# A change to a kernel

A Trainium2 kernel in raw Bass. Each change is traced through the code before it is run; then its result is given, and at the end why.

## The inputs

From the reference program:

~~~python
kernel_name = 'mk_sandwich_d1_jaxref_r8_2a0493'
~~~

The reference program's inputs, by name, type and shape:

~~~text
L0_attn_x: float32 [4, 512, 256]
L0_attn_Wq: float32 [2048, 256]
L0_attn_Wkv: float32 [256, 256]
L0_attn_Wkvh: float32 [32, 256]
L0_attn_Wg: float32 [32, 256]
L0_attn_Wout: float32 [256, 2048]
L0_ffn_router: float32 [256, 8]
L0_ffn_w_up_gate: float32 [8, 256, 352]
L0_ffn_w_down: float32 [8, 176, 256]
L0_ffn_shared_w_up_gate: float32 [256, 1408]
L0_ffn_shared_w_down: float32 [704, 256]
~~~

## The kernel

This version passes the check below. Parts that the changes do not touch are left out, as marked.

~~~python
from contextlib import ExitStack
import numpy as np
import concourse.bass as bass
from concourse import mybir
F32 = mybir.dt.float32
F32R = mybir.dt.float32r
BF16 = mybir.dt.bfloat16
U32 = mybir.dt.uint32
ALU = mybir.AluOpType
ACT = mybir.ActivationFunctionType
AX = mybir.AxisListType
P = 128
# ... lines 13 to 23 left out
def decoder_layer(nc, x, wq, w0, wout, cos_t, sin_t, ident, causal, before, iota8,
                  router, w_up, w_dn, sw_up, sw_dn, out, dims):
    B, SEQ, H, D, E, NE, NS, CAP, HID, SHID = dims
    T = B * SEQ
    TILES = T // P
    TPB = SEQ // P
    EO = E // P
# ... lines 31 to 38 left out
    SH = 3
    PART = [SH * P, NS * SHID - SH * P]
    SHW = [[min(P, w - i * P) for i in range(SH)] for w in PART]
# ... lines 42 to 58 left out
    xg_dram = nc.dram_tensor("slot_inputs", [NE * CAP, E], F32).ap()
    yg_dram = nc.dram_tensor("slot_outputs", [NE * CAP, E], F32).ap()
    x_v = x.rearrange("(b t p) e -> b p t e", p=P, t=TPB)
    out_v = out.rearrange("(b t p) e -> b p t e", p=P, t=TPB)
    with ExitStack() as ctx:
        def sem(name):
            return ctx.enter_context(nc.semaphore(name))
        ps = [ctx.enter_context(nc.psum_tensor(f"ps{i}", [P, 512], F32)) for i in range(8)]
# ... lines 67 to 71 left out
        KB = 1024
        SLAB = 207 * KB
        ctx.enter_context(nc.sbuf_tensor("slab", [P, SLAB // 4], F32))
        def place(name, at, shape, dt=F32):
            return nc.alloc_sbuf_tensor_at(name, [P] + list(shape), dt, offset=slab0 + at)
        X_AT, XT_HI, XT_LO, Y_AT = 0, 16 * KB, 32 * KB, 48 * KB
        R1 = 64 * KB
        R2 = R1 + 40 * KB
        PT_AT = R2 + 72 * KB
        ROPE = PT_AT + 10 * KB
        SW0 = ROPE + 4 * KB
        small_at = [SW0 + EO * 2 * PART[0] * 4]
        def small(name, shape, dt=F32):
            size = int(np.prod(shape)) * (2 if dt == BF16 else 4)
            at = small_at[0]
            small_at[0] += -(-size // 32) * 32
            assert small_at[0] <= SLAB
            return place(name, at, shape, dt)
        x_sb = place("x_sb", X_AT, [TILES, E])
        xt_hi = place("xt_hi", XT_HI, [EO, T], F32R)
        xt_lo = place("xt_lo", XT_LO, [EO, T], F32R)
# ... lines 93 to 118 left out
        rope_sb = place("rope_sb", ROPE, [2 * SEQ])
# ... lines 120 to 123 left out
        f_t, fcum_t, kvh_t, hc_t = (
            place(n, R2 + 8 * KB + k * 2 * KB, [SEQ])[:, :] for k, n in enumerate(("f_t", "fcum_t", "kvh_t", "hc_t")))
# ... lines 126 to 134 left out
        after = [R1 + 20 * KB]
# ... lines 136 to 140 left out
        oh, pos_sb, pos_oh = routing("oh", [2, TILES, NE]), routing("pos_sb", [TILES, NE]), routing("pos_oh", [2, TILES, NE])
# ... lines 142 to 146 left out
        def split_view(n, at=0):
# ... lines 148 to 151 left out
        at = R2
        sdn_sb = place("sdn_sb", at, [2, SH, E])
        at += 2 * SH * E * 4
# ... lines 155 to 162 left out
        at = R2 + 32 * KB
        s_hid = place("s_hid", at, [2, SH, SEQ])
        hid, hid2, sg, sg2 = (place(n, at + k * 2 * HC * 4, [2, HC]) for k, n in enumerate(("hid", "hid2", "sg", "sg2")))
        at += 2 * SH * SEQ * 4
        s_sg = place("s_sg", at, [SH, SEQ])
        at += SH * SEQ * 4
        yo = place("yo", at, [ST, E])[:, :, :]
        at += ST * E * 4
        LO = 64
        hid_hi, hid2_both, hid_lo = (place(n, at + k * CAP * 4, [CAP], F32R) for k, n in enumerate(("hid_hi", "hid2_both", "hid_lo")))
        at += 3 * CAP * 4
        dn_hi, dn2_both, dn_lo, dn2_lo = (place(n, at + k * E * 4, [E], F32R)[:, :]
                                          for k, n in enumerate(("dn_hi", "dn2_both", "dn_lo", "dn2_lo")))
# ... lines 176 to 182 stand in the diff
        id_f = small("id_f", [P])
        causal_row = small("causal_row", [SEQ])
        zeros = small("zeros", [E])
        vcol = small("vcol", [TPB, B * H])
        stats = small("stats", [TILES, 6])
        mv = small("mv", [TILES, 2])
        eps_sb = small("eps_sb", [1])
        std, rstd, shift, var_eps = (small(n, [TILES]) for n in ("std", "rstd", "shift", "var_eps"))
        neg_half = small("neg_half", [TPB])
        neg_mean = small("neg_mean", [TILES])
# ... lines 193 to 199 stand in the diff
        chosen, counts = ([small(f"{n}{g}", [NE, w], BF16) for g, w in enumerate(group_w)] for n in ("chosen", "counts"))
        same_expert = small("same_expert", [NE, group_w[0]], BF16)
        same_expert2 = small("same_expert2", [NE, group_w[1]], BF16)
        gap, egap, den = (small(n, [TILES]) for n in ("gap", "egap", "den"))
        cw, pos, keep = (small(n, [2, TILES]) for n in ("cw", "pos", "keep"))
        at_in, at_out = (small(n, [2, TILES], U32) for n in ("at_in", "at_out"))
# ... lines 206 to 212 left out
        w0_hi_ready, w0_split, rt_hi_ready, consts_made = (
            sem("w0_hi_ready"), sem("w0_split"), sem("rt_hi_ready"), sem("consts_made"))
# ... lines 215 to 232 left out
        proj_psum, y_taken = sem("proj_psum"), sem("y_taken")
        y_n_ready, x2_ready = sem("y_n_ready"), sem("x2_ready")
        xt2_psum, xt2_hi, xt2_lo = sem("xt2_psum"), sem("xt2_hi"), sem("xt2_lo")
        var2_ready, rstd2_ready, std2_ready, shift_ready = (
            sem("var2_ready"), sem("rstd2_ready"), sem("std2_ready"), sem("shift_ready"))
        xn2_ready, out_normed = sem("xn2_ready"), sem("out_normed")
        zeros_made, slots_cleared = sem("zeros_made"), sem("slots_cleared")
# ... lines 240 to 247 stand in the diff
        scattered = sem("scattered")
        xg_in, up_in, dn_in = ([sem(f"{n}{r}") for r in range(2)] for n in ("xg_in", "up_in", "dn_in"))
        up_hi_ready, up_ready = sem("up_hi_ready"), sem("up_ready")
        xg_psum, xg_hi_ready, xg_ready = sem("xg_psum"), sem("xg_hi_ready"), sem("xg_ready")
        gu_psum, silu_ready, gu_free = sem("gu_psum"), sem("silu_ready"), sem("gu_free")
# ... lines 253 to 260 left out
        def tok(b):
            return slice(b * SEQ, (b + 1) * SEQ)
# ... lines 263 to 281 left out
        def xg_src(bank):
            return ps[2][:, 0:EO * P].rearrange("p (o n) -> p o n", o=EO) if bank == 2 else ps[bank][:]
        def xg_dst(buf, o):
            return buf[:, :, XG_W:CAP] if o is None else buf[:, o, 0:XG_W]
        YO_BANKS = [(0, 2), (2, 2), (4, 1)]
        TURN_BANKS = [(4, 5), (6, 3), (7, 4), (6, 7)]
        GATE_BANK, KEY_BANK, VALUE_BANK = [2, 4, 5, 6], [1, 5, 6, 7], [7, 6, 7, 6]
        FACTOR_STEP = 7
# ... lines 290 to 297 stand in the diff
        def sw_cols(part, i):
            g, w = 2 * P * i, SHW[part][i]
            return ((g, g + w), (g + w, g + 2 * w)) if SHG[part][i] == 2 else ((g, g + 2 * w),)
        def sh_products(j, i, n):
            part = j // B
            return part * B * sum(SHG[0]) + j % B * sum(SHG[part]) + sum(SHG[part][:i]) + n
        def three_pass(pe, psum, w_hi, w_lo, m_hi, m_lo):
            for o in range(EO):
                for j, (w, m) in enumerate(((w_hi, m_hi), (w_hi, m_lo), (w_lo, m_hi))):
                    last = pe.matmul(psum, w(o), m(o), start=(o == 0 and j == 0),
                                     stop=(o == EO - 1 and j == 2))
            return last
        block = ctx.enter_context(nc.Block())
        @block.sync
        def _(sp):
            sp.dma_start(x_sb[:, 0:2, :], x_v[0, :, 0:2, :]).then_inc(x_in[0], 16)
            sp.dma_start(w0_raw[:], w0).then_inc(w0_in, 16)
            sp.dma_start(id_f[:], ident).then_inc(id_in, 16)
# ... lines 316 to 319 left out
            sp.dma_start(rt_raw[:], router).then_inc(consts_in, 16)
# ... lines 321 to 411 left out
            with sp.Fori(0, NE // 2 - 1) as pair:
                expert_steps(pair * 2, False)
            expert_steps(NE - 2, True)
# ... lines 415 to 423 left out
        def _(act):
# ... lines 425 to 440 left out
            def head_of(b):
                for o in range(EO):
                    act.wait_ge(xt_psum, b * EO + o + 1)
                    act.copy(xt_hi[:, o, tok(b)], ps[TURN_BANKS[b][o]][:]).then_inc(xt_hi_ready, 1)
            def gates_of(b):
                act.wait_ge(gate_psum, b + 1)
                rows, src = slice(2 * H * b, 2 * H * (b + 1)), ps[GATE_BANK[b]]
                if b:
                    act.copy(kvh_t[rows, :], src[0:2 * H, :])
                    act.copy(f_t[rows, :], src[2 * H:4 * H, :]).then_inc(gate_copied, 1)
# ... lines 451 to 462 left out
            def values_of(b):
                act.wait_ge(v_psum, b + 1)
                act.copy(vp[:, b * TPB:(b + 1) * TPB, :], ps[VALUE_BANK[b]][:]).then_inc(v_ready, 1)
            def head_of_wq(h0, h1):
                act.wait_ge(wq_in[h0 // WCH], 16)
                act.copy(wq_hi[:, h0:h1, :, :].rearrange("p h o d -> p (h o d)"),
                         wq_raw[:, h0:h1, :].rearrange("p h n -> p (h n)")).then_inc(wq_hi_ready, 1)
            def head_of_wo(h):
                act.wait_ge(wo_in[h // WCH], 16)
                act.copy(wo_hi[:, h, :], wo_raw[:, h, :]).then_inc(wo_hi_ready, 1)
            def swap_q(i):
# ... lines 474 to 476 left out
                act.copy(q_sw[0:64, :], ps_qo[64:128, :])
                act.copy(q_sw[64:128, :], ps_qo[0:64, :]).then_inc(q_swapped, 1)
            def exps(i, groups=range(3)):
                for k in groups:
# ... lines 481 to 484 left out
                    for nt in tiles:
                        bank, at = s_slot(nt)
                        w = P * (nt + 1)
                        ins = act.activation(prob[:, i % 2, ROW_AT[nt]:ROW_AT[nt] + w], ps_s[bank][:, at:at + w], ACT.Exp,
# ... lines 489 to 497 left out
            def head_of_keys(i):
# ... lines 499 to 501 left out
                act.copy(k_hi[:, i % 2, :], kh_row[:, i % 2, :]).then_inc(kh_hi_ready, 1)
            def head_of_queries(i):
# ... lines 504 to 506 left out
                act.copy(q_hi[:, i % 2, :], q_sw[:]).then_inc(q_hi_ready, 1)
            def head_of_output(i):
# ... lines 509 to 511 left out
                act.copy(o_hi[:, i % 2, :], o_t[:]).then_inc(o_hi_ready, 1)
# ... lines 513 to 519 left out
            def turned_head(b):
                for o in range(EO):
                    act.wait_ge(xt2_psum, b * EO + o + 1)
                    act.copy(xt_hi[:, o, tok(b)], ps[turn_bank(b, o)][:]).then_inc(xt2_hi, 1)
            def silus(j, tiles=range(SH)):
                for i in tiles:
# ... lines 526 to 536 stand in the diff
                    src = ps[5][:].rearrange("p (m b c) -> p m b c", m=TPB, b=B)[:, :, 1:, H:]
                    act.copy(vcol[:, :, H:].rearrange("p m (b h) -> p m b h", b=B - 1), src).then_inc(vcol_ready, 1)
                else:
                    src = ps[6][:, 0:TPB * 2 * H].rearrange("p (m c) -> p m c", m=TPB)[:, :, H:]
                    act.copy(vcol[:, :, 0:H], src).then_inc(vcol_ready, 1)
# ... lines 542 to 544 left out
            act.copy(w0_hi[:], w0_raw[:]).then_inc(w0_hi_ready, 1)
# ... lines 546 to 604 left out
            turned_head(1)
            x_normed(2)
            turned_head(2)
            def first_sum(j):
                for half in range(2):
# ... lines 610 to 623 stand in the diff
            act.activation(egap[:], gap[:], ACT.Exp).then_inc(egap_ready, 1)
            first_sum(2)
            first_sum(3)
            def expert_head(e):
                for k, (bank, dst) in enumerate(XG_BANKS):
                    act.wait_ge(xg_psum, 3 * e + (k + 1))
                    act.copy(xg_dst(xg_hi, dst), xg_src(bank)).then_inc(xg_hi_ready, 1)
            def expert_steps(e0, last):
                for r in range(2):
# ... lines 633 to 643 left out
                    for k, (t0, n) in enumerate(YO_BANKS):
                        act.wait_ge(yo_psum, 3 * e + (k + 1))
                        act.copy(yo[:, t0:t0 + n, :], ps[6 + k % 2][:, 0:n * E]).then_inc(yo_ready, 1)
            def down_head(e, r):
                act.wait_ge(dn_in[r], 8 * (e - r) + 16)
                act.copy(dn_hi, dn_sb[:, r, 0, :])
                act.copy(dn2_both[0:LO, :], dn_sb[0:LO, r, 1, :])
                act.copy(dn2_both[LO:LO + H2, :], dn_sb[0:H2, r, 1, :]).then_inc(dn_hi_ready, 1)
            act.sem_inc(yo_ready, 3)
            expert_head(0)
            with act.Fori(0, NE // 2 - 1) as pair:
                expert_steps(pair * 2, False)
            expert_steps(NE - 2, True)
            silus(B)
            for n, (t0, t1) in enumerate(LAST_LN):
# ... lines 659 to 667 left out
        def _(pe):
            pe.wait_ge(id_in, 16)
            def turn_x(b):
# ... lines 671 to 677 left out
                for o in range(EO):
                    for t in range(TPB):
                        ins = pe.transpose(ps[TURN_BANKS[b][o]][:, t * P:(t + 1) * P],
                                           xn[:, b % 2, t, o * P:(o + 1) * P], id_f[:])
                    ins.then_inc(xt_psum, 1)
            def project_rows(psum, cols, b):
                return three_pass(pe, psum, lambda o: w0_hi[:, o, cols], lambda o: w0_lo[:, o, cols],
                                  lambda o: xt_hi[:, o, tok(b)], lambda o: xt_lo[:, o, tok(b)])
            def gates(b):
# ... lines 687 to 690 left out
                project_rows(ps[GATE_BANK[b]][:], slice(2 * P, 3 * P), b).then_inc(gate_psum, 1)
            def keys(b):
# ... lines 693 to 695 left out
                project_rows(ps[KEY_BANK[b]][:], slice(0, P), b).then_inc(k_psum, 1)
            def values(b):
                if b == 3:
                    pe.wait_ge(gate_copied, 4)
                for t in range(TPB):
                    ts = slice(b * SEQ + t * P, b * SEQ + (t + 1) * P)
                    ins = three_pass(pe, ps[VALUE_BANK[b]][:, t * P:(t + 1) * P], lambda o: xt_hi[:, o, ts],
                                     lambda o: xt_lo[:, o, ts], lambda o: w0_hi[:, o, P:2 * P], lambda o: w0_lo[:, o, P:2 * P])
                ins.then_inc(v_psum, 1)
            def turn_factors(k):
                pe.wait_ge(hc_ready, k + 1)
                bank, n = (5, 2 * H * B) if k else (6, 2 * H)
                if not k:
                    pe.wait_ge(v_ready, 2)
                for mt in range(TPB):
                    ins = pe.transpose(ps[bank][:, mt * n:(mt + 1) * n], hc_t[0:n, mt * P:(mt + 1) * P], id_f[0:n, 0:n])
                ins.then_inc(vcol_psum, 1)
            def queries(i):
# ... lines 714 to 721 left out
                three_pass(pe, ps_qo[:], lambda o: wq_hi[:, h, o, :], lambda o: wq_lo[:, h, o, :],
                           lambda o: xt_hi[:, o, tok(b)], lambda o: xt_lo[:, o, tok(b)]).then_inc(q_psum, 1)
            def scores(i, groups=range(3)):
# ... lines 725 to 727 left out
                for k in groups:
# ... lines 729 to 731 left out
                    for nt in tiles:
                        bank, at = s_slot(nt)
                        w = P * (nt + 1)
                        qs = slice(nt * P, (nt + 1) * P)
                        passes = ((q_rot, kh),) if i < PLAIN else ((q_hi, k_hi), (q_hi, k_lo), (q_lo, k_hi))
                        for j, (q_, k_) in enumerate(passes):
                            ins = pe.matmul(ps_s[bank][:, at:at + w], q_[:, r, qs], k_[:, r, 0:w],
# ... lines 739 to 741 left out
            def turn_probs(i, groups):
                pe.wait_ge(exp_ready, 3 * i + 3)
                for k in groups:
# ... lines 745 to 752 left out
                    for mt in PT_BANKS[k]:
                        bank, at = pt_slot(mt)
                        for nt in range(mt, NT):
                            src = ROW_AT[nt] + mt * P
                            dst = at + (nt - mt) * P
                            ins = pe.transpose(ps_pt[bank][:, dst:dst + P], prob[:, i % 2, src:src + P], id_f[:])
                    ins.then_inc(pt_psum, 1)
            def weigh_values(i):
# ... lines 761 to 766 left out
                for k, tiles in enumerate(PT_BANKS):
                    pe.wait_ge(pt_rest_ready, 2 * i + k) if k else pe.wait_ge(pt_first_ready, i + 1)
                    for mt in tiles:
                        cols = slice(COL_AT[mt], COL_AT[mt] + SEQ - mt * P)
# ... lines 771 to 773 left out
            def gather_output(i):
                h, b, r = head(i), batch(i), i % 2
                if h == 0 and b:
                    pe.wait_ge(y_taken, 2 * b)
# ... lines 778 to 780 left out
                for j, (w, o_) in enumerate(((wo_hi, o_hi), (wo_lo, o_hi), (wo_hi, o_lo))):
# ... lines 782 to 788 left out
            def turn(b):
# ... lines 790 to 792 left out
                elif b < B - 1:
                    pe.wait_ge(xt2_lo, b * EO)
                for o in range(EO):
                    for t in range(TPB):
                        ins = pe.transpose(ps[turn_bank(b, o)][:, t * P:(t + 1) * P],
# ... lines 798 to 814 stand in the diff
                ts = group_tiles(g)
                dst = ps[TOKEN_BANK[g]][:, POS_AT:POS_AT + (ts.stop - ts.start) * NE]
                pe.matmul(dst, before_b[:], chosen[g][:].rearrange("p e t -> p (e t)"), start=True, stop=False)
                pe.matmul(dst, ones_b[:], counts[g][:].rearrange("p e t -> p (e t)"), start=False, stop=True) \
# ... lines 819 to 869 left out
            def shared_up(j, tiles=range(SH)):
                c = j % B
                sw_hi, sw_lo = sw_hl[j // B]
                for i in tiles:
                    if j % B:
                        pe.wait_ge(s_hid_ready, (j - 1) * SH + i + 1)
                    for k, (a, z) in enumerate(sw_cols(j // B, i)):
                        three_pass(pe, ps[2 * i + k][0:z - a, :], lambda o: sw_hi[:, o, a:z], lambda o: sw_lo[:, o, a:z],
                                   lambda o: xt_hi[:, o, tok(c)], lambda o: xt_lo[:, o, tok(c)]).then_inc(s_psum_g, 1)
            def shared_down(j):
                n = j // B
                pe.wait_ge(s_hid_ready, (j + 1) * SH)
                for half in range(2):
                    if j % B:
                        pe.wait_ge(sy_taken, 2 * j - 1 + half)
                    if j == 2 and half == 1:
                        pe.wait_ge(pos_taken, 2)
                    for q in range(2):
                        t = 2 * half + q
                        for i in range(SH):
                            ins = pe.matmul(ps[6 + half][:, q * E:(q + 1) * E],
# ... lines 891 to 915 stand in the diff
            shared_down(2)
            shared_down(3)
            def turn_slots(e, r):
                pe.wait_ge(xg_in[r], 8 * (e - r) + 16)
                for k in range(EO):
                    for t in range(4):
                        ins = pe.transpose(ps[k][:, t * P:(t + 1) * P], xg[:, r, t, k * P:(k + 1) * P], id_f[:])
                    ins.then_inc(xg_psum, 1)
                for k in range(EO):
                    ins = pe.transpose(ps[2][:, k * P:(k + 1) * P], xg[:, r, 4, k * P:(k + 1) * P], id_f[:])
                ins.then_inc(xg_psum, 1)
            def expert_up(e, r, c):
                m = 2 * e + c
                cs = slice(c * HC, (c + 1) * HC)
                w_hi_, w_lo_ = up_hl[r]
                for k, (a, z) in enumerate(((0, P), (P, 2 * P), (2 * P, UPW))):
# ... lines 932 to 935 left out
                    three_pass(pe, ps[3 + k][0:z - a, 0:HC], lambda o: w_hi_[:, o, a:z], lambda o: w_lo_[:, o, a:z],
                               lambda o: xg_hi[:, o, cs], lambda o: xg_lo[:, o, cs]).then_inc(gu_psum, 1)
            def expert_down(e):
                pe.wait_ge(dn_ready, e + 1)
                for k, (t0, n) in enumerate(YO_BANKS):
# ... lines 941 to 943 left out
                    for q in range(n):
                        ts = slice((t0 + q) * P, (t0 + q + 1) * P)
# ... lines 946 to 963 left out
            pe.wait_ge(s_hid_ready, B * SH)
            turn_slots(0, 0)
            pe.wait_ge(sy_taken, 2 * B)
            with pe.Fori(0, NE // 2 - 1) as pair:
                expert_steps(pair * 2, False)
            expert_steps(NE - 2, True)
            pe.wait_ge(sw_split, 2)
            shared_up(B)
            pe.wait_ge(yo_ready, 3 * NE + 3)
            for j in range(B, 2 * B):
                if j + 1 < 2 * B:
                    shared_up(j + 1)
                shared_down(j)
        @block.vector
        def _(dve):
            count = [0]
            def done(ins):
                count[0] += 1
                ins.then_inc(dve_c, 1)
                dve.wait_ge(dve_c, count[0])
# ... lines 984 to 987 left out
            for m in (same_expert, same_expert2):
                done(dve.memset(m[:], 1.0))
                dve.memset(m[:, :, 0:1], 0.0)
            done(dve.memset(ones_t, 1.0))
            def stats_of_x(b):
                ts = slice(b * TPB, (b + 1) * TPB)
# ... lines 994 to 998 left out
                done(ins)
                for t in range(b * TPB, (b + 1) * TPB):
                    ins = dve.bn_aggr(mv[:, t, :], stats[:, t, :])
                if b:
                    done(ins)
                    dve.tensor_scalar(neg_mean[:, ts], mv[:, ts, 0], -1.0, None, ALU.mult)
                    dve.tensor_scalar(var_eps[:, ts], mv[:, ts, 1], EPS, None, ALU.add).then_inc(var_ready, 1)
                else:
                    ins.then_inc(var_ready, 1)
            def normalize_first():
                dve.wait_ge(std_ready, 1)
                done(dve.reciprocal(rstd[:, 0:TPB], std[:, 0:TPB]))
                for t in range(TPB):
                    dve.tensor_scalar(xn[:, 0, t, :], x_sb[:, t, :], mv[:, t, 0:1], rstd[:, t:t + 1],
                                      ALU.subtract, ALU.mult).then_inc(xn_ready, 1)
            def rest_of(b):
                for o in range(EO):
                    dve.wait_ge(xt_hi_ready, b * EO + o + 1)
                    dve.tensor_tensor(xt_lo[:, o, tok(b)], ps[TURN_BANKS[b][o]][:],
                                      xt_hi[:, o, tok(b)].bitcast(F32), ALU.subtract).then_inc(xt_lo_ready, 1)
# ... lines 1019 to 1024 left out
            def products_of_gates(k):
# ... lines 1026 to 1028 left out
                done(dve.tensor_tensor_scan(fcum_t[0:n, 1:SEQ], f_t[0:n, 0:SEQ - 1], ones_t[0:n, 0:SEQ - 1], 1.0,
                                            ALU.mult, ALU.mult))
            def scaled_gates(k):
                n = 2 * H * B if k else 2 * H
                done(dve.tensor_tensor(kvh_t[0:n, :], kvh_t[0:n, :] if k else ps[GATE_BANK[0]][0:n, :], fcum_t[0:n, :], ALU.mult))
            def sums_of_gates(k):
# ... lines 1035 to 1038 left out
                dve.tensor_tensor_scan(hc_t[0:n, :], ones_t[0:n, :], kvh_t[0:n, :], 0.0, ALU.mult, ALU.add).then_inc(hc_ready, 1)
# ... lines 1040 to 1042 left out
            def maxima(i, groups=range(3)):
                for k in groups:
                    dve.wait_ge(s_psum, 3 * i + (k + 1))
                    for nt in S_BANKS[k]:
                        bank, at = s_slot(nt)
                        s_ = ps_s[bank][:, at:at + P * (nt + 1)]
                        ins = dve.tensor_tensor_reduce(s_, s_, causal_row[:, (NT - 1 - nt) * P:], 1.0, BIG, ALU.add, ALU.min,
                                                       neg_max[:, i % 2, nt:nt + 1])
                    ins.then_inc(max_ready, 1)
            def rest_turned(i):
# ... lines 1053 to 1055 left out
                for k in (1, 2):
                    dve.wait_ge(pt_psum, 3 * i + (k + 1))
                    for mt in PT_BANKS[k]:
                        bank, at = pt_slot(mt)
# ... lines 1060 to 1063 left out
            def rest_of_keys(i):
                dve.wait_ge(kh_hi_ready, i + 1 - PLAIN)
                dve.tensor_tensor(k_lo[:, i % 2, :], kh_row[:, i % 2, :], k_hi[:, i % 2, :].bitcast(F32), ALU.subtract) \
# ... lines 1067 to 1073 left out
            def inverses(i):
# ... lines 1075 to 1077 left out
                done(dve.reciprocal(row_inv[:, i % 2, :, 0], row_sum[:, i % 2, :]))
                dve.transpose(inv_t[:, i % 2, :, :].rearrange("p t c -> p (t c)"),
                              row_inv[:, i % 2, :, :].rearrange("p t c -> p (t c)")).then_inc(inv_ready, 1)
            def rest_of_wo(h):
                dve.wait_ge(wo_hi_ready, h + 1)
                dve.tensor_tensor(wo_lo[:, h, :], wo_raw[:, h, :], wo_hi[:, h, :].bitcast(F32), ALU.subtract) \
                    .then_inc(wo_ready, 1)
            def take_back(b):
                dve.wait_ge(proj_psum, H * (b + 1))
                for half in range(2):
                    dve.tensor_copy(y_back[:, half, tok(b)], ps_acc[half][:]).then_inc(y_taken, 1)
            def tile_stats(t0, t1, src):
                for t in range(t0, t1):
                    ins = dve.bn_stats(stats[:, t, :], src(t))
                done(ins)
# ... lines 1093 to 1096 left out
            def variances(b):
                t0, t1 = b * TPB, (b + 1) * TPB
                done(mean_and_var(t0, t1))
                dve.tensor_scalar(var_eps[:, t0:t1], mv[:, t0:t1, 1], EPS, None, ALU.add).then_inc(var2_ready, 1)
            def stats_of_y(b):
                dve.wait_ge(y_taken, 2 * (b + 1))
                tile_stats(b * TPB, (b + 1) * TPB, lambda t: y_tile(b, t - b * TPB))
            def normalize_y(b, t):
                dve.wait_ge(rstd2_ready, 2 * b + 1)
                g = b * TPB + t
                dve.tensor_scalar(y_tile(b, t), y_tile(b, t), mv[:, g, 0:1], rstd[:, g:g + 1],
                                  ALU.subtract, ALU.mult).then_inc(y_n_ready, 1)
# ... lines 1109 to 1114 left out
            def scale_x2(b):
                dve.wait_ge(rstd2_ready, 2 * b + 2)
                shift_of(slice(b * TPB, (b + 1) * TPB), shift)
            def rest_of_turned(b):
                for o in range(EO):
                    dve.wait_ge(xt2_hi, b * EO + o + 1)
                    dve.tensor_tensor(xt_lo[:, o, tok(b)], ps[turn_bank(b, o)][:], xt_hi[:, o, tok(b)].bitcast(F32),
                                      ALU.subtract).then_inc(xt2_lo, 1)
            def split_shared(n):
# ... lines 1124 to 1127 left out
                dve.tensor_tensor(sw_lo, sw_raw[n], sw_hi.bitcast(F32), ALU.subtract).then_inc(sw_split, 1)
            def first_scaled_keys(i):
                dve.wait_ge(kh_row_in[i], 16)
                dve.wait_ge(kt_ready, 1)
                dve.tensor_tensor(kh[:, i, :], kt[:, tok(0)], kh_row[:, i, :], ALU.mult).then_inc(kh_ready, 1)
# ... lines 1133 to 1161 left out
            for i in range(UNITS):
# ... lines 1163 to 1198 left out
                if i + 3 < UNITS:
                    rest_of_keys(i + 3)
                if i == UNITS - 3:
                    dve.wait_ge(q_psum, UNITS)
                    dve.wait_ge(kh_ready, UNITS)
# ... lines 1204 to 1213 stand in the diff
                for t in range(ts.start, ts.stop):
                    ins = dve.max_index(top_at[:, t, :], top[:, t, :], logit[:, t, :])
                done(ins)
                ins = dve.tensor_tensor(gap[:, ts], top[:, ts, 1], top[:, ts, 0], ALU.subtract)
                if g == len(GROUPS) - 1:
                    ins.then_inc(gap_ready, 1)
                done(dve.tensor_copy(top_f[:, ts, :], top_at[:, ts, :]))
                nt = ts.stop - ts.start
                for k in range(2):
                    ins = dve.tensor_tensor(oh[:, k, ts, :], iota_sb[:].unsqueeze(1).to_broadcast([P, nt, NE]),
                                            top_f[:, ts, k:k + 1].to_broadcast([P, nt, NE]), ALU.is_equal)
                done(ins)
                done(dve.tensor_tensor(chosen[g][:].rearrange("p e t -> p t e"), oh[:, 0, ts, :], oh[:, 1, ts, :], ALU.add))
                ins = dve.tensor_tensor_scan(counts[g][:].rearrange("p e t -> p (e t)"),
                                             (same_expert, same_expert2)[g][:].rearrange("p e t -> p (e t)"),
                                             chosen[g][:].rearrange("p e t -> p (e t)"), 0.0, ALU.mult, ALU.add)
                if g:
                    done(ins)
                    last = group_w[g - 1] - 1
                    ins = dve.tensor_tensor(counts[g][:], counts[g][:],
                                            counts[g - 1][:, :, last:last + 1].to_broadcast([P, NE, nt]), ALU.add)
                ins.then_inc(chosen_ready, 1)
            def find_slots(g):
                ts = group_tiles(g)
                nt = ts.stop - ts.start
                dve.wait_ge(pos_psum, g + 1)
                done(dve.tensor_copy(pos_sb[:, ts, :].rearrange("p t e -> p e t"),
                                     ps[TOKEN_BANK[g]][:, POS_AT:POS_AT + nt * NE].rearrange("p (e t) -> p e t", e=NE)))
                dve.sem_inc(pos_taken, 1)
                for k in range(2):
                    ins = dve.tensor_tensor(pos_oh[:, k, ts, :], oh[:, k, ts, :], pos_sb[:, ts, :], ALU.mult)
                done(ins)
                done(dve.tensor_reduce(pos[:, :, ts], pos_oh[:, :, ts, :], AX.X, ALU.add))
                expert_of = top_f[:, ts, 0:2].rearrange("p t k -> p k t")
                dve.scalar_tensor_tensor(slot[:, :, ts], expert_of, float(CAP), pos[:, :, ts], ALU.mult, ALU.add)
                done(dve.tensor_scalar(keep[:, :, ts], pos[:, :, ts], float(CAP), None, ALU.is_lt))
                done(dve.scalar_tensor_tensor(slot_in[:, :, ts], keep[:, :, ts], -SKIP, slot[:, :, ts],
                                              ALU.mult, ALU.add))
                dve.tensor_scalar(at_in[:, :, ts], slot_in[:, :, ts], SKIP, None, ALU.add).then_inc(slots_ready, 1)
                done(dve.tensor_scalar(pos[:, :, ts], pos[:, :, ts], float(CAP - 1), None, ALU.min))
                dve.scalar_tensor_tensor(at_out[:, :, ts], expert_of, float(CAP), pos[:, :, ts], ALU.mult, ALU.add) \
                    .then_inc(rows_known, 1)
            def shared_hidden(j, tiles=range(SH)):
                for i in tiles:
                    w, n = SHW[j // B][i], SHG[j // B][i]
                    ups = ps[2 * i + 1][0:w, :] if n == 2 else ps[2 * i][w:2 * w, :]
                    dve.wait_ge(s_silu, j * SH + i + 1)
                    dve.wait_ge(s_psum_g, sh_products(j, i, n))
                    dve.tensor_tensor(s_hid[0:w, j % 2, i, :], s_sg[0:w, i, :], ups, ALU.mult).then_inc(s_hid_ready, 1)
            def shared_sum(j, halves=range(2)):
                for half in halves:
                    dve.wait_ge(sy_psum, 2 * j + half + 1)
                    t = (j % B) * TPB + 2 * half
                    dst = y_sb[:, t:t + 2, :].rearrange("p t e -> p (t e)")
# ... lines 1268 to 1282 stand in the diff
                                   y_back[:, :, tok(B - 1)], ALU.add))
            dve.sem_inc(x2_ready, 1)
            stats_of_x2(B - 1)
            variances(B - 1)
            shared_hidden(1, [0, 1])
            scale_x2(B - 1)
            shared_hidden(1, range(2, SH))
            rest_of_turned(B - 1)
            shared_hidden(2, [0])
            choose(1)
            shared_hidden(2, range(1, SH))
            find_slots(1)
            shared_hidden(3)
            dve.wait_ge(egap_ready, 1)
            done(dve.tensor_scalar(den[:], egap[:], 1.0, None, ALU.add))
            done(dve.reciprocal(cw[:, 0, :], den[:]))
            done(dve.tensor_tensor(cw[:, 1, :], cw[:, 0, :], egap[:], ALU.mult))
            done(dve.tensor_tensor(cw[:], cw[:], keep[:], ALU.mult))
            def expert_rest(e):
                for k, (bank, o) in enumerate(XG_BANKS):
                    dve.wait_ge(xg_hi_ready, 3 * e + (k + 1))
                    dve.tensor_tensor(xg_dst(xg_lo, o), xg_src(bank), xg_dst(xg_hi, o).bitcast(F32),
                                      ALU.subtract).then_inc(xg_ready, 1)
            def expert_steps(e0, last):
                for r in range(2):
                    e = e0 + r
                    for c in range(2):
                        m = 2 * e + c
                        cs = slice(c * HC, (c + 1) * HC)
# ... lines 1312 to 1317 left out
                        dve.tensor_tensor(hid_lo[:, cs], hid[:, c, :], hid_hi[:, cs].bitcast(F32),
                                          ALU.subtract).then_inc(hid_ready, 1)
# ... lines 1320 to 1325 left out
                        dve.tensor_tensor(hid2_both[LO:LO + H2, cs], hid2[0:H2, c, :],
                                          hid2_both[0:H2, cs].bitcast(F32), ALU.subtract).then_inc(hid_ready, 1)
# ... lines 1328 to 1334 left out
            with dve.Fori(0, NE // 2 - 1) as pair:
                expert_steps(pair * 2, False)
            expert_steps(NE - 2, True)
            split_shared(1)
            def routed_sum(pair):
                for k in range(2):
                    for t in range(2 * pair, 2 * pair + 2):
# ... lines 1342 to 1345 left out
                        dve.scalar_tensor_tensor(y_sb[:, t, :], got[:, g % GR, :], cw[:, k, t:t + 1], y_sb[:, t, :],
                                                 ALU.mult, ALU.add).then_inc(got_used, 1)
                dve.wait_ge(got_used, 4 * (pair + 1))
            def piece_stats(n):
                t0, t1 = LAST_LN[n]
                dve.wait_ge(sy_taken, 2 * B + t1 // 2)
                tile_stats(t0, t1, lambda t: y_sb[:, t, :])
                mean_and_var(t0, t1).then_inc(var2_ready, 1)
            def piece_scale(n):
                ts = slice(*LAST_LN[n])
                dve.wait_ge(std2_ready, n + 1)
                done(dve.reciprocal(rstd[:, ts], std[:, ts]))
                shift_of(ts, out_shift)
            def add_x(t0, t1):
                for t in range(t0, t1):
                    dve.wait_ge(out_normed, t + 1)
                    dve.tensor_tensor(y_sb[:, t, :], x_sb[:, t, :], y_sb[:, t, :], ALU.add).then_inc(out_ready["dve"], 1)
            shared_hidden(B)
            for b in range(B - 1):
                shared_hidden(B + b + 1)
# ... lines 1366 to 1381 left out
        def _(pool):
# ... lines 1383 to 1385 left out
            pool.tensor_tensor(w0_lo[:], w0_raw[:], w0_hi[:].bitcast(F32), ALU.subtract).then_inc(w0_split, 1)
            def rest_of_wq(h0, h1):
                pool.wait_ge(wq_hi_ready, wq_part(h0) + 1)
                hs = slice(h0, h1)
                pool.tensor_tensor(wq_lo[:, hs, :, :].rearrange("p h o d -> p (h o d)"),
                                   wq_raw[:, hs, :].rearrange("p h n -> p (h n)"),
                                   wq_hi[:, hs, :, :].bitcast(F32).rearrange("p h o d -> p (h o d)"),
                                   ALU.subtract).then_inc(wq_ready, 1)
            def inverse_std(b):
                ts = slice(b * TPB, (b + 1) * TPB)
                pool.wait_ge(var_ready, b + 1)
                pool.tensor_tensor(rstd[:, ts], var_eps[:, ts], neg_half[:], ALU.pow).then_inc(rstd_ready, 1)
                pool.wait_ge(rstd_ready, b)
                pool.tensor_tensor(shift[:, ts], neg_mean[:, ts], rstd[:, ts], ALU.mult).then_inc(xshift_ready, 1)
# ... lines 1400 to 1408 stand in the diff
                pool.wait_ge(k_swapped, b + 1)
                pool.tensor_tensor(k_sw[:], k_sw[:], sin_sb, ALU.mult).then_inc(k_sin_ready, 1)
                pool.wait_ge(k_sin_ready, b + 1)
                pool.wait_ge(k_cos_ready, b + 1)
                pool.tensor_tensor(kt[:, tok(b)], k_cos[:], k_sw[:], ALU.add).then_inc(kt_ready, 1)
# ... lines 1414 to 1416 left out
            def rotate(i):
                pool.wait_ge(q_cos_ready, i + 1)
                pool.wait_ge(q_sin_ready, i + 1)
                if i < PLAIN:
                    pool.tensor_tensor(q_rot[:, i, :], q_cos[:], q_sw[:], ALU.add).then_inc(q_ready, 1)
                else:
                    pool.tensor_tensor(q_sw[:], q_cos[:], q_sw[:], ALU.add).then_inc(q_sum_ready, 1)
            def rest_of_queries(i):
                pool.wait_ge(q_hi_ready, i + 1 - PLAIN)
                pool.tensor_tensor(q_lo[:, i % 2, :], q_sw[:], q_hi[:, i % 2, :].bitcast(F32), ALU.subtract) \
                    .then_inc(q_ready, 1)
            def scale_keys(i):
                pool.wait_ge(kh_row_in[i % 2], 16 * (i // 2 + 1))
                pool.tensor_tensor(kh_row[:, i % 2, :], kt[:, tok(batch(i))], kh_row[:, i % 2, :], ALU.mult) \
                    .then_inc(kh_scaled, 1)
            def rest_of_output(i):
                pool.wait_ge(o_hi_ready, i + 1)
                pool.tensor_tensor(o_lo[:, i % 2, :], o_t[:], o_hi[:, i % 2, :].bitcast(F32), ALU.subtract) \
                    .then_inc(o_lo_ready, 1)
            def add_y(b, half):
# ... lines 1437 to 1439 left out
                pool.tensor_tensor(xs, xs, y_back[:, half, tok(b)], ALU.add).then_inc(x2_ready, 1)
            def inverse_std2(b, k):
                pool.wait_ge(var2_ready, 2 * b + k + 1)
                ts = slice(b * TPB, (b + 1) * TPB)
                pool.tensor_tensor(rstd[:, ts], var_eps[:, ts], neg_half[:], ALU.pow).then_inc(rstd2_ready, 1)
# ... lines 1445 to 1462 left out
            for i in range(UNITS):
# ... lines 1464 to 1472 left out
                for b in range(B - 1):
                    n = i - back_step(b)
                    if n == 2 or n == 9:
                        inverse_std2(b, n // 9)
                    if n == 5 or n == 7:
                        add_y(b, n // 7)
                if i + 3 < UNITS:
                    rest_of_queries(i + 3)
# ... lines 1481 to 1495 stand in the diff
            def split_up(e, r, first):
                hi, lo = up_hl[r]
                pool.wait_ge(up_in[r], 8 * (e - r) + 16)
                if not first:
# ... lines 1500 to 1502 left out
                pool.tensor_tensor(lo, up_raw[:, r, :, :], hi.bitcast(F32), ALU.subtract).then_inc(up_ready, 1)
            def rest_of_down(e, r):
                pool.wait_ge(dn_hi_ready, e + 1)
                pool.tensor_tensor(dn_lo, dn_sb[:, r, 0, :], dn_hi.bitcast(F32), ALU.subtract)
                pool.tensor_tensor(dn2_lo[0:H2, :], dn_sb[0:H2, r, 1, :], dn2_both[0:H2, :].bitcast(F32),
                                   ALU.subtract).then_inc(dn_ready, 1)
            pool.wait_ge(s_psum_g, sh_products(B, 0, 0))
            pool.wait_ge(pad_ready, 1)
            for e in range(NE + 1):
                if e < NE:
# ... lines 1513 to 1516 left out
            pool.wait_ge(rows_known, len(GROUPS))
            pool.wait_ge(yo_stored, 16 * NE + 16)
            for g in range(2 * TILES):
# ... lines 1520 to 1522 left out
                pool.indirect_dma_start(
                    got[:, g % GR, :], None, yg_dram[:, :],
                    bass.IndirectOffsetOnAxis(ap=at_out[:, k, t:t + 1], axis=0),
                    bounds_check=NE * CAP - 1, oob_is_err=False).then_inc(got_in[g % GR], 16)
            for t in range(TPB, (B - 1) * TPB):
                pool.wait_ge(out_normed, t + 1)
                pool.tensor_tensor(y_sb[:, t, :], x_sb[:, t, :], y_sb[:, t, :], ALU.add).then_inc(out_ready["pool"], 1)
def kernel(**inputs):
# ... lines 1531 to 1537 left out
    B, SEQ, E = x.shape
    D = wkv.shape[0] // 2
    H = wq.shape[0] // D
    NE, HID = w_dn.shape[:2]
    J = sw_dn.shape[0]
    NS = 2
    EO = E // 128
    CAP = int(_np.ceil(B * SEQ * 2 / NE * 1.25))
# ... lines 1546 to 1548 left out
    ug = _np.zeros((NE, E, 2 * 128 + 64 + H2), x.dtype)
# ... lines 1550 to 1552 left out
    dn = _np.zeros((NE, 128, 2, E), x.dtype)
# ... lines 1554 to 1558 left out
    for n in range(NS):
        for a, (i, w) in enumerate(tiles):
# ... lines 1561 to 1568 left out
    arrays = {
# ... lines 1570 to 1578 left out
        "iota8": _np.tile(_np.arange(NE, dtype=f32), (128, 1)),
        "router": rows(_np.concatenate([router, _np.zeros((E, 32 - NE), router.dtype)], axis=1)),
        "w_up": ug.reshape(NE, EO, 128, -1).transpose(0, 2, 1, 3),
# ... lines 1582 to 1589 left out
    decoder_layer(nc, *args, out, (B, SEQ, H, D, E, NE, NS, CAP, HID, SHID))
    r = _run(nc, [arrays], core_ids=[0])
    return r.results[0]["out_0_dram"].reshape(B, SEQ, E)
~~~

## The check

Each version is built for the chip and then run in the instruction-level simulator with its race detector on. The run must end, and the outputs must be finite and agree with the reference within bounds. A version can fail by a data race, a semaphore race, a deadlock, NaN or inf, wrong values, a read of memory that it has not written, or a refusal by the build. The simulator fills memory that was never written with NaN and refuses most reads of bytes that still belong to an earlier tile.

## Change 1, to the kernel above

~~~diff
--- before.py
+++ after.py
@@ -176,7 +176,6 @@
         assert at + 4 * E * 4 <= R2 + 72 * KB
         xg_hi = place("xg_hi", PT_AT, [EO, CAP], F32R)
         xg_lo = place("xg_lo", PT_AT + 5 * KB, [EO, CAP], F32R)
-        logit_rows = place("logit_rows", ROPE, [SEQ])
         logit, top, top_f = (place(n, ROPE + 2 * KB + k * TILES * NE * 4, [TILES, NE]) for k, n in enumerate(("logit", "top", "top_f")))
         top_at = place("top_at", ROPE + 2 * KB + 3 * TILES * NE * 4, [TILES, NE], U32)
         out_shift = place("out_shift", ROPE, [TILES])
@@ -193,7 +192,7 @@
         neg_max, row_sum = (small(n, [2, NT]) for n in ("neg_max", "row_sum"))
         row_inv, inv_t = (small(n, [2, NT, SQ]) for n in ("row_inv", "inv_t"))
         rt_raw = small("rt_raw", [EO, 32])
-        rt_hi, rt_lo = (small(n, [EO, 32], F32R) for n in ("rt_hi", "rt_lo"))
+        rt_hl = small("rt_hl", [EO, 2 * NE], F32R)
         before_b, ones_b = (small(n, [P], BF16) for n in ("before_b", "ones_b"))
         iota_sb = small("iota_sb", [NE])
         group_w = [TPB * (B - 1), TPB]
@@ -240,8 +239,7 @@
         sw_in, sdn_in, sw_split_hi, sw_split = sem("sw_in"), sem("sdn_in"), sem("sw_split_hi"), sem("sw_split")
         s_psum_g, s_silu, s_hid_ready, sy_psum, sy_taken = (
             sem("s_psum_g"), sem("s_silu"), sem("s_hid_ready"), sem("sy_psum"), sem("sy_taken"))
-        logit_psum, logit_copied, token_psum = (
-            sem("logit_psum"), sem("logit_copied"), sem("token_psum"))
+        token_psum = sem("token_psum")
         gap_ready, egap_ready, rows_known = sem("gap_ready"), sem("egap_ready"), sem("rows_known")
         chosen_ready, pos_psum, pos_taken, slots_ready = (
             sem("chosen_ready"), sem("pos_psum"), sem("pos_taken"), sem("slots_ready"))
@@ -290,8 +288,7 @@
         def turn_bank(b, o):
             return (1 if b < B - 1 else 0) + o
         GROUPS = [tuple(range(B - 1)), (B - 1,)]
-        LOGIT_BANKS = [(4, 5, 3), (6,)]
-        TOKEN_BANK = [6, 7]
+        TOKEN_BANK = [5, 7]
         POS_AT = 384
         def group_tiles(g):
             return slice(GROUPS[g][0] * TPB, (GROUPS[g][-1] + 1) * TPB)
@@ -526,11 +523,6 @@
                     w = SHW[j // B][i]
                     act.wait_ge(s_psum_g, sh_products(j, i, 1))
                     act.activation(s_sg[0:w, i, :], ps[2 * i][0:w, :], ACT.Silu).then_inc(s_silu, 1)
-            def logits_copied(g):
-                act.wait_ge(logit_psum, g + 1)
-                for n, bank in enumerate(LOGIT_BANKS[g]):
-                    ins = act.copy(logit_rows[32 * n:32 * (n + 1), :], ps[bank][0:32, :])
-                ins.then_inc(logit_copied, 1)
             def factors_as_columns(k):
                 act.wait_ge(vcol_psum, k + 1)
                 if k:
@@ -610,14 +602,12 @@
                     act.wait_ge(sy_psum, 2 * j + half + 1)
                     t = j * TPB + 2 * half
                     act.copy(y_sb[:, t:t + 2, :].rearrange("p t e -> p (t e)"), ps[6 + half][:]).then_inc(sy_taken, 1)
-            logits_copied(0)
             silus(0)
             silus(1)
             x_normed(B - 1)
             first_sum(0)
             turned_head(B - 1)
             first_sum(1)
-            logits_copied(1)
             silus(2)
             silus(3)
             act.wait_ge(gap_ready, 1)
@@ -798,17 +788,16 @@
                                            xn2[:, b * TPB + t, o * P:(o + 1) * P], id_f[:])
                     ins.then_inc(xt2_psum, 1)
             def logits(g):
-                for n, b in enumerate(GROUPS[g]):
-                    pe.wait_ge(xt2_lo, (b + 1) * EO)
-                    ins = three_pass(pe, ps[LOGIT_BANKS[g][n]][0:32, :], lambda o: rt_hi[:, o, :],
-                                     lambda o: rt_lo[:, o, :], lambda o: xt_hi[:, o, tok(b)], lambda o: xt_lo[:, o, tok(b)])
-                ins.then_inc(logit_psum, 1)
-            def turn_logits(g):
-                pe.wait_ge(logit_copied, g + 1)
-                n = 32 * len(GROUPS[g])
-                for t in range(TPB):
-                    ins = pe.transpose(ps[TOKEN_BANK[g]][:, t * n:(t + 1) * n], logit_rows[0:n, t * P:(t + 1) * P],
-                                       id_f[0:n, 0:n])
+                ts = group_tiles(g)
+                for t in range(ts.start, ts.stop):
+                    pe.wait_ge(xt2_lo, (t // TPB + 1) * EO)
+                    at = (t - ts.start) * 2 * NE
+                    tokens = slice(t * P, (t + 1) * P)
+                    for o in range(EO):
+                        pe.matmul(ps[TOKEN_BANK[g]][:, at:at + 2 * NE], xt_hi[:, o, tokens], rt_hl[:, o, :],
+                                  start=(o == 0), stop=False)
+                        ins = pe.matmul(ps[TOKEN_BANK[g]][:, at:at + NE], xt_lo[:, o, tokens], rt_hl[:, o, 0:NE],
+                                        start=False, stop=(o == EO - 1))
                 ins.then_inc(token_psum, 1)
             def positions(g):
                 pe.wait_ge(chosen_ready, g + 1)
@@ -891,25 +880,22 @@
                                             s_hid[0:SHW[n][i], j % 2, i, t * P:(t + 1) * P], sdn_sb[0:SHW[n][i], n, i, :],
                                             start=(i == 0), stop=(i == SH - 1))
                     ins.then_inc(sy_psum, 1)
+            logits(0)
             pe.wait_ge(sw_split, 1)
-            logits(0)
-            shared_up(0, [0])
-            pe.wait_ge(y_taken, 2 * B)
-            turn_logits(0)
-            shared_up(0, range(1, SH))
+            shared_up(0, [0, 1])
             positions(0)
+            pe.wait_ge(pos_taken, 1)
+            shared_up(0, range(2, SH))
             shared_up(1)
             pe.wait_ge(sdn_in, 16 * len(RUNS))
-            pe.wait_ge(pos_taken, 1)
+            pe.wait_ge(y_taken, 2 * B)
             pe.wait_ge(s_hid_ready, SH + 1)
             shared_down(0)
             turn(B - 1)
             shared_down(1)
-            pe.wait_ge(sy_taken, 3)
-            logits(1)
             shared_up(2, [0])
             pe.wait_ge(sy_taken, 4)
-            turn_logits(1)
+            logits(1)
             shared_up(2, range(1, SH))
             positions(1)
             shared_up(3)
@@ -1204,10 +1190,10 @@
                     split_shared(0)
             def choose(g):
                 ts = group_tiles(g)
-                n = len(GROUPS[g])
                 dve.wait_ge(token_psum, g + 1)
-                turned = ps[TOKEN_BANK[g]][:, 0:TPB * n * 32].rearrange("p (t b c) -> p t b c", t=TPB, b=n)
-                done(dve.tensor_copy(logit[:, ts, :].rearrange("p (b t) e -> p t b e", b=n), turned[:, :, :, 0:NE]))
+                parts = ps[TOKEN_BANK[g]][:, 0:(ts.stop - ts.start) * 2 * NE].rearrange("p (t c) -> p t c", c=2 * NE)
+                done(dve.tensor_copy(logit[:, ts, :], parts[:, :, NE:]))
+                done(dve.tensor_tensor(logit[:, ts, :], parts[:, :, 0:NE], logit[:, ts, :], ALU.add))
                 for t in range(ts.start, ts.stop):
                     ins = dve.max(top[:, t, :], logit[:, t, :])
                 done(ins)
@@ -1268,15 +1254,15 @@
                     dve.tensor_tensor(dst, ps[6 + half][:], dst, ALU.add).then_inc(sy_taken, 1)
             rest_of_turned(1)
             rest_of_turned(2)
+            choose(0)
+            shared_hidden(0, [0])
+            find_slots(0)
             take_back(B - 1)
             stats_of_y(B - 1)
             variances(B - 1)
+            shared_hidden(0, range(1, SH))
             for t in range(TPB):
                 normalize_y(B - 1, t)
-            choose(0)
-            shared_hidden(0, [0, 1])
-            find_slots(0)
-            shared_hidden(0, range(2, SH))
             dve.wait_ge(y_n_ready, TPB * B)
             done(dve.tensor_tensor(x_sb[:, (B - 1) * TPB:, :].rearrange("p (o t) e -> p o (t e)", o=EO),
                                    x_sb[:, (B - 1) * TPB:, :].rearrange("p (o t) e -> p o (t e)", o=EO),
@@ -1400,9 +1386,9 @@
             def constants():
                 pool.wait_ge(consts_in, 4 * 16)
                 pool.tensor_scalar(before_b[:], before_f[:], -1.0, None, ALU.add)
-                pool.tensor_copy(rt_hi[:], rt_raw[:]).then_inc(rt_hi_ready, 1)
+                pool.tensor_copy(rt_hl[:, :, 0:NE], rt_raw[:, :, 0:NE]).then_inc(rt_hi_ready, 1)
                 pool.wait_ge(rt_hi_ready, 1)
-                pool.tensor_tensor(rt_lo[:], rt_raw[:], rt_hi[:].bitcast(F32), ALU.subtract)
+                pool.tensor_tensor(rt_hl[:, :, NE:], rt_raw[:, :, 0:NE], rt_hl[:, :, 0:NE].bitcast(F32), ALU.subtract)
                 pool.memset(causal_row[:, 0:SEQ - P], 0.0)
                 pool.tensor_scalar(causal_row[:, SEQ - P:], causal_f[:], -1.0, None, ALU.mult).then_inc(consts_made, 1)
             def roped_keys(b):
@@ -1481,15 +1467,16 @@
                 if i and wq_head(i - 1) is not None:
                     rest_of_wq(wq_head(i - 1), wq_head(i - 1) + 1)
             rest_of_output(UNITS - 1)
-            inverse_std2(B - 1, 0)
             pool.wait_ge(slots_cleared, 8 * 16)
             for g in range(len(GROUPS)):
                 ts = group_tiles(g)
                 pool.wait_ge(slots_ready, g + 1)
                 for t in range(ts.start, ts.stop):
-                    if t == 2:
+                    if t == 4:
                         inverse_std2(B - 1, 1)
                     for k in range(2):
+                        if t == 1 and k == 1:
+                            inverse_std2(B - 1, 0)
                         pool.indirect_dma_start(
                             xg_dram[:, :], bass.IndirectOffsetOnAxis(ap=at_in[:, k, t:t + 1], axis=0), xn2[:, t, :],
                             None, bounds_check=NE * CAP - 1, oob_is_err=False).then_inc(scattered, 16)
~~~

### Trace

1. Hunks in order.
- `logit_rows` (ROPE region) goes.
- `rt_hi`/`rt_lo` [EO,32] become `rt_hl` [EO, 2*NE].
- Semaphores `logit_psum` and `logit_copied` go.
- `LOGIT_BANKS` goes, and `TOKEN_BANK` changes from [6,7] to [5,7].
- ACT loses both `logits_copied` calls.
- PE `logits` now puts tokens on partitions, writes `TOKEN_BANK[g]` and increments `token_psum`; `turn_logits` goes.
- PE main order: `logits(0)` moves ahead of the `sw_split` wait, `positions(0)` and `pos_taken` move before tile 2 of `shared_up(0)`, the `y_taken` wait moves down, `sy_taken >= 3` goes, and `logits(1)` follows `shared_up(2, [0])`.
- DVE `choose` copies one half of the parts and adds the other. `choose(0)`/`find_slots(0)` move before `take_back(B-1)`.
- Pool `constants` fills `rt_hl`, and both `inverse_std2(B-1, ..)` calls move inside the scatter loop.

2. Sizes. The bank lists have four entries, so B=4. TURN_BANKS pairs and `XG_BANKS` handling give EO=2, TPB=4, and iota8 suggests NE=8. Group 0 covers 12 tiles: t=0 uses columns 0:16, t=6 uses 96:112, t=11 uses 176:192. Positions use 384:480. Group 1 covers tiles 12..15, `at` 0..48, ending at 64. Nothing overlaps, and each fits a 512-column bank.

3. Are the sums right? For o=0, the hi matmul with `start=True` covers 16 columns: hi*rt_hi and hi*rt_lo. The lo matmul adds xt_lo*rt_hi to the first eight. For o=1 both accumulate. The next tile's start clears written-bits in the whole bank (the Trainium skill's PSUM page), but the earlier tile takes no more additions, so its data stays. Columns NE: never see `stop=True`; the same page says last_mm has no observable effect on hardware. `choose` adds both halves: one PSUM input and one SBUF input, which is legal for VectorE, and the copy is fenced by `done`.

4. `rt_hl` writers: Pool copies the low half, waits `rt_hi_ready`, then writes the NE: half from `rt_raw[:, :, 0:NE]`. A later `consts_made` increment follows on Pool. The old code published `rt_lo` by the same increment. DVE's wait on it is in omitted lines; `logits(0)` runs only after xt2_lo counts that come very late.

5. Is bank 5 free for `logits(0)`? Old `logits(0)` also wrote banks 4, 5 and 3 before `y_taken`. The dropped preceding `sw_split` wait comes from a `split_shared(0)` inside the unit loop. The PE queue has finished its attention work by then. Bank maps for the attention lists are omitted, but nothing printed places a late reader in bank 5.

6. Banks 1 and 2 held `turn(2)` output. `logits(0)` ends with `xt2_lo >= 6` (t=8..11), so both readers of `turn(2)` are done before `shared_up(0, [0, 1])` writes banks 0..3. Bank 2 is now written before `y_taken`; since turns during attention used banks 1 and 2, it is not an accumulator that `take_back` still reads.

7. Bank 5 against `shared_up(0)` tile 2 (banks 4, 5): `positions(0)` then `wait_ge(pos_taken, 1)`. That increment follows the DVE copy out of columns 384 and up, and `choose(0)` had already read the logits. Ordered.

8. Deadlock around group 0? DVE: `rest_of_turned(2)`, `choose(0)` (token_psum 1), `shared_hidden(0,[0])` (silu tile 0, PE already past it), `find_slots(0)` (pos_psum 1), `take_back(3)`, variances gives var2_ready 7, then hidden tiles 1 and 2. PE reaches tile 2 after pos_taken. Pool: slots_ready 1, scatters t=0, then at t=1,k=1 waits var2_ready 7, which arrives. `normalize_y` then gets rstd2_ready 7. At t=4 Pool waits var2_ready 8, given by the second `variances(B - 1)`, which depends on y_n_ready 16 and no later Pool work. `scale_x2(3)` waits rstd2_ready 8, which then comes. No cycle.

9. PE continues: `shared_up(1)` waits s_hid_ready 1,2,3; then y_taken 8, s_hid_ready 4, `shared_down(0)` in banks 6 and 7, guarded by y_taken. `turn(B-1)` writes `turn_bank(3,o)` = 0+o, banks 0 and 1.

10. Who reads banks 0 and 1 after `turn(3)`? ACT `turned_head(3)` copies `ps[turn_bank(b, o)]` after xt2_psum 7 and 8. DVE `rest_of_turned(3)` reads the same banks after xt2_hi 7 and 8, giving xt2_lo 7 and 8.

11. Who next writes them? Old order: `wait sy_taken 3`, then `logits(1)`, whose `xt2_lo >= 8` covered both readers, then `shared_up(2, [0])`. The new order is `turn(B-1)`, `shared_down(1)`, `shared_up(2, [0])`. Its only wait is `s_hid_ready, (j - 1) * SH + i + 1` = 4, already met before `shared_down(0)`. It then writes `ps[2*i + k]` = ps[0] (and ps[1] if SHG is 2) with start=True.

12. Does `shared_down(1)` cover them indirectly? It waits s_hid_ready 6, which is `shared_hidden(1, range(2, SH))`, placed on DVE before `rest_of_turned(B - 1)`. It waits sy_taken 1 for half 0 and 2 for half 1; those come from `first_sum(0)`, placed on ACT before `turned_head(B-1)`. The `j == 2` branch does not apply. The sy_taken 3 wait, which followed `turned_head(3)` on ACT, is removed, and `sy_taken, 4` now stands after `shared_up(2, [0])`. Nothing orders ACT's and DVE's reads of bank 0 before PE's new write.

13. Could time alone hide it? `shared_down(1)` puts twelve small matmuls between, while ACT and DVE need two copies and two subtractions of 512 columns in a chain, and DVE must first wait for ACT. Bank 0's DVE read may well be caught. Even where it is not, the ordering edge is absent.

14. Remaining places: `logits(1)` in bank 7 after sy_taken 4 is clear of `shared_down(1)`, and `positions(1)` follows `choose(1)`. `shared_hidden(2,[0])` before `choose(1)` on DVE needs no PE work after `shared_up(2,[0])`, so no deadlock.

15. Weighing: arithmetic, space and waits elsewhere close. The fault is the unordered PE overwrite of banks 0/1 against ACT and DVE reads of `turn(3)`'s result, present on every schedule as a missing edge. The forecast is a data race; wrong values would be its consequence and are reported later.

Verdict before the run: it fails with a data race (chance of passing: 5 in 100).

### Result

The version failed with a data race.

~~~text
PsumBankConflict: PSUM bank conflict (core 0): PE WRITE(ps0) and the earlier Activation READ(ps0) both use PSUM bank 0, partitions 0-31, and nothing orders them: the earlier instruction is Activation instruction #743 and engine PE is only synchronized with Activation instructions through #742.
Prior Instruction I-2606 : ACT TensorCopy wait:S[xt2_psum]>=7 out=[dt.float32r@xt_hi_50_set+1536:[[4096, 128], [1, 512]]] in=[dt.float32@ps0_set:[[512, 128], [1, 512]]]  update:S[xt2_hi]++1
Current Instruction I-7590 :  PE Matmult wait:S[s_hid_ready]>=4 out=[dt.float32@ps0_set:[[512, 128], [1, 512]]] in=[dt.float32r@xt_hi_50_set+1024:[[4096, 128], [1, 512]], dt.float32r@w_hi_98_set:[[1536, 128], [1, 128]]] start_tensor_calc=True stop_tensor_calc=False tile_size=(128, 128) tile_position=(0, 0) 
~~~

## Trying a fix

Steps 10 to 12 of the trace found this. I-2606 is ACT's `turned_head` copy of `ps0`, waiting for xt2_psum 7; I-7590 is PE's first matmul of `shared_up(2, [0])`, waiting only for s_hid_ready 4. PE must first wait until both readers have left banks 0 and 1.

~~~diff
--- before.py
+++ after.py
@@ -894,4 +894,5 @@
             turn(B - 1)
             shared_down(1)
+            pe.wait_ge(xt2_lo, B * EO)
             shared_up(2, [0])
             pe.wait_ge(sy_taken, 4)
~~~

`xt2_lo` reaches 8 only after DVE's last subtraction from bank 1, and DVE waited for ACT's copies through `xt2_hi` 8, so one wait covers both banks and both readers. No deadlock follows: `rest_of_turned(B - 1)` needs only `shared_up(1)`, `turn(B - 1)` and the sum of `shared_down(0)`, all already issued. The main risk is a later fault hidden so far, perhaps among left-out bank or memory users; the printed order shows none. Chance of passing: 88 in 100.

The patched version passed the check.

The run confirms that the added edge removes the conflict and that no deadlock or later fault follows in the check; the patched version was not run on a chip. The patch cures the fault and gives up only the overlap of `shared_up(2, [0])` with those reads. "needs only" in the forecast is false: `scale_x2(B - 1)` on DVE first waits for `rstd2_ready` 8, which Pool gives at `if t == 4:`.

## Why change 1 failed

Before the change, `pe.wait_ge(sy_taken, 3)`, whose increment comes from `first_sum(1)` after `turned_head(B - 1)` on ACT, and the wait of `logits(1)` for `xt2_lo` 8 protected banks 0 and 1.

The message gives the rule that unordered use of one bank and 32-partition quadrant by two engines fails. The Trainium skill's PSUM page says the hardware does not arbitrate and that colliding reads return wrong data. A late DVE read would also get the new product, so a chip can be harmed; how often is not run.

The trace in hindsight. The verdict before the run was right, by the real cause. Steps 11 and 12 decided it, and their counts hold on recount, as do the twelve matmuls of step 13 (2 × 2 × 3).

One detail of step 1 is false: only `inverse_std2(B - 1, 0)` moves into the scatter loop, while `inverse_std2(B - 1, 1)` was already there and moves from `t == 2` to `t == 4`. The verdict does not rest on it, and step 8 uses the right places.

The result settles the ACT pair on bank 0. DVE's read, which the trace also named, is not in the message but is covered by the same wait. The patched version, which adds one line only, settles for the check the doubts over `rt_hl`, bank 5, the early bank writes and deadlock. Steps 4, 5 and 6 leaned on left-out lines or a guess about attention's banks; step 13's timing was a guess too.

To carry over. When a PE block is moved past another or a wait is cut, list the waits that no longer come before the later code and find which writes to PSUM banks relied on them. For each earlier reader of such a bank, check that some wait still ahead of the write, directly or through another engine, counts an increment that comes only once that reader's last read has completed, as one on the read itself or on a later compute instruction of its engine does.
